# Splitting of the weights into high and low fp32r parts in the first tile: shared out anew among the Scalar, Vector and GpSimd engines

A Trainium2 kernel in raw Bass, reviewed for correctness before it was run.

## The reference

~~~python
import numpy as np
import jax
import jax.numpy as jnp
def _softmax(x, axis=-1):
    return jax.nn.softmax(x, axis=axis)
def _gelu(x):
    return jax.nn.gelu(x, approximate=True)
def _silu(x):
    return jax.nn.silu(x)
def _sigmoid(x):
    return jax.nn.sigmoid(x)
def _layernorm(x, axis=-1, eps=1e-5):
    m = jnp.mean(x, axis=axis, keepdims=True)
    v = jnp.var(x, axis=axis, keepdims=True)
    return (x - m) / jnp.sqrt(v + eps)
def _scatter_add(tgt, idx, src, axis=0):
    return tgt.at[idx].add(src)
def _segment_sum(src, seg, n):
    return jax.ops.segment_sum(src, seg, n)
kernel_name = 'mk_rec_standalone_d1_rec_89bba4'
def setup_inputs(seed: int = 0):
    np.random.seed(seed)
    _w = jnp.asarray
    def _rec_inputs():
        import jax
        import jax.numpy as jnp
        _rk = jax.random.key(seed)
        r_x = -0.000153849 + 1.00027 * jax.random.normal(jax.random.fold_in(_rk, 1), (4096, 24, 64), jnp.float32)
        return r_x
    r_x = _rec_inputs()
    def _L0_rec_setup():
        import jax, jax.numpy as jnp
        import numpy as np
        import itertools
        FIELD_NUM = 24
        def _pair_idx(field_num):
            pairs = np.array(list(itertools.combinations(range(field_num), 2)), dtype=np.int32)
            return (pairs[:, 0], pairs[:, 1])
        key = jax.random.key(seed)
        k1, k2 = jax.random.split(key)
        B, F, E = (4096, FIELD_NUM, 64)
        P = F * (F - 1) // 2
        x = jax.random.normal(k1, (B, F, E), dtype=jnp.float32)
        W = jax.random.normal(k2, (P, E, E), dtype=jnp.float32) * 0.05
        return {'x': x, 'W': W}
    _L0_rec_all = _L0_rec_setup()
    _L0_rec_in = {k: v for k, v in _L0_rec_all.items() if k in ('W', )}
    del _L0_rec_all
    return {
        "r_x": r_x,
        "L0_rec_W": _L0_rec_in["W"],
    }
def reference(r_x, L0_rec_W):
    import jax
    import jax.numpy as jnp
    def _L0_rec_ref(x, W):
        import jax, jax.numpy as jnp
        import numpy as np
        import itertools
        FIELD_NUM = 24
        def _pair_idx(field_num):
            pairs = np.array(list(itertools.combinations(range(field_num), 2)), dtype=np.int32)
            return (pairs[:, 0], pairs[:, 1])
        i_idx, j_idx = _pair_idx(x.shape[1])
        xi = x[:, i_idx, :]
        xj = x[:, j_idx, :]
        return jnp.einsum('bpe,pef->bpf', xi, W) * xj
    y = _L0_rec_ref(r_x, L0_rec_W)
    return y
_drawn_inputs = setup_inputs
def setup_inputs(seed=0):
    import zlib
    import numpy as np
    out = dict(_drawn_inputs(seed))
    spreads = {}
    factors = {}
    for name, (base, spread) in spreads.items():
        noise = np.random.default_rng([zlib.crc32(name.encode()), seed]).standard_normal(out[name].shape)
        drawn = base * np.exp(spread * noise) if base else spread * noise
        out[name] = jnp.asarray(drawn.astype(out[name].dtype))
    for name, factor in factors.items():
        out[name] = (out[name] * factor).astype(out[name].dtype)
    return out
~~~

## The kernel before

This version passed the check below.

~~~python
import concourse.bass as bass
from concourse import mybir
from contextlib import ExitStack
P = 128
BANK = 512
SLOT_BANKS = 2
SLOTS = 4
def pairwise_bilinear(nc, x, w, out):
    fp32 = mybir.dt.float32
    fp32r = mybir.dt.float32r
    ALU = mybir.AluOpType
    B, F, E = x.shape
    TILES = B // P
    LAST = TILES // 2 - 1
    FIELDS = F - 1
    PAIRS = F * (F - 1) // 2
    FIRST_PAIR = [i * (2 * F - i - 1) // 2 for i in range(F)]
    BANK_PAIRS = BANK // E
    SLOT_PAIRS = SLOT_BANKS * BANK_PAIRS
    def pair_cols(i0, i1):
        return slice(FIRST_PAIR[i0] * E, FIRST_PAIR[i1] * E)
    products = []
    for i in range(FIELDS):
        partners = F - 1 - i
        n = -(-partners // SLOT_PAIRS)
        cut = [partners * c // n for c in range(n + 1)]
        products += [(i, a, b - a) for a, b in zip(cut, cut[1:])]
    PRODUCTS = len(products)
    GROUP_FIELDS = SLOT_BANKS * BANK // (2 * P)
    GROUPS = [(f, min(f + GROUP_FIELDS, FIELDS)) for f in range(0, FIELDS, GROUP_FIELDS)]
    AHEAD_AFTER = [9, 11, 13, 15, 19, FIELDS - 1]
    OWN_BEFORE = [0, 1, 2, 3, 4, 4]
    def plan(first, last):
        uses = []
        for i in range(FIELDS):
            if first:
                uses += [("own", g) for g in range(len(GROUPS)) if OWN_BEFORE[g] == i]
            uses += [("product", n) for n, piece in enumerate(products) if piece[0] == i]
            if not last:
                uses += [("ahead", g) for g in range(len(GROUPS)) if AHEAD_AFTER[g] == i]
        skew = -len(uses) if first else 0
        holder = {}
        if not first:
            for u, (kind, n) in enumerate(STEADY_USES):
                holder[u % SLOTS] = (kind, n, -1)
        planned = []
        for u, (kind, n) in enumerate(uses):
            slot = (u + skew) % SLOTS
            planned.append((kind, n, slot, holder.get(slot)))
            holder[slot] = (kind, n, 0)
        return planned
    STEADY_USES = [(kind, n) for kind, n, _, _ in [
        u for i in range(FIELDS) for u in
        [("product", n, 0, 0) for n, piece in enumerate(products) if piece[0] == i]
        + [("ahead", g, 0, 0) for g in range(len(GROUPS)) if AHEAD_AFTER[g] == i]]]
    assert len(STEADY_USES) % SLOTS == 0
    CHUNKS = [(0, 2), (2, 4), (4, 6), (6, 8), (8, 10), (10, 12), (12, 15), (15, FIELDS)]
    chunk_start = [min(n for n, piece in enumerate(products) if piece[0] >= i0) for i0, _ in CHUNKS]
    chunk_end = chunk_start[1:] + [PRODUCTS]
    W_PARTS = [(0, 1), (1, 2)] + CHUNKS[1:]
    W_LOW_ON_VECTOR = 3
    x_tiles = x.rearrange("(c h p) f e -> c h p (f e)", h=2, p=P)
    out_tiles = out.rearrange("(c h p) q e -> c h p (q e)", h=2, p=P)
    w_cols = w.rearrange("e q f -> e (q f)")
    with ExitStack() as ctx:
        def sb(name, shape, dt=fp32):
            return ctx.enter_context(nc.sbuf_tensor(name, shape, dt))
        def sem(name):
            return ctx.enter_context(nc.semaphore(name))
        w_split = sb("w_split", [P, PAIRS * E], fp32r)
        x_sb = [sb(f"x_sb{h}", [P, F * E]) for h in range(2)]
        x_split = sb("x_split", [P, FIELDS, 3, E], fp32r)
        xt_sb = sb("xt_sb", [P, FIELDS, 2, P], fp32r)
        out_sb = sb("out_sb", [P, PAIRS * E])
        identity = sb("identity", [P, P])
        slots = [ctx.enter_context(nc.psum_tensor(f"slot{s}", [P, SLOT_BANKS * BANK], fp32)) for s in range(SLOTS)]
        zeroed = sem("zeroed")
        identity_ready = sem("identity_ready")
        w_loaded = [sem(f"w_loaded{n}") for n in range(len(W_PARTS))]
        w_high_ready = sem("w_high_ready")
        w_ready = [sem(f"w_ready{n}") for n in range(len(W_PARTS))]
        x_loaded = [sem(f"x_loaded{h}") for h in range(2)]
        x_high_ready = sem("x_high_ready")
        x_split_ready = sem("x_split_ready")
        transposes_ready = sem("transposes_ready")
        xt_ready = sem("xt_ready")
        product_ready = sem("product_ready")
        scaled = sem("scaled")
        stored = [sem(f"stored{c}") for c in range(len(CHUNKS))]
        block = ctx.enter_context(nc.Block())
        X0_PARTS = [GROUPS[0], (GROUPS[0][1], FIELDS)]
        def splits(tile):
            return tile + len(X0_PARTS)
        def all_couples(eng, couple_of_tiles):
            couple_of_tiles(0, True, False)
            with eng.Fori(1, LAST) as c:
                couple_of_tiles(c, False, False)
            couple_of_tiles(LAST, False, True)
        def plan_of(h, first, last):
            return plan(first and h == 0, last and h == 1)
        @block.sync
        def _(sp):
            for n, (i0, i1) in enumerate(W_PARTS):
                cols = pair_cols(i0, i1)
                sp.dma_start(out_sb[0:E, cols], w_cols[:, cols]).then_inc(w_loaded[n], 16)
            def store(c, first, last):
                for h in range(2):
                    for n, (i0, i1) in enumerate(CHUNKS):
                        sp.wait_ge(scaled, (c * 2 + h) * PRODUCTS + chunk_end[n])
                        cols = pair_cols(i0, i1)
                        sp.dma_start(out_tiles[c, h, :, cols], out_sb[:, cols]).then_inc(stored[n], 16)
            all_couples(sp, store)
            for n in range(len(CHUNKS)):
                sp.wait_ge(stored[n], 16 * TILES)
        @block.scalar
        def _(act):
            act.dma_start(x_sb[0][:], x_tiles[0, 0]).then_inc(x_loaded[0], 16)
            act.dma_start(x_sb[1][:], x_tiles[0, 1]).then_inc(x_loaded[1], 16)
            def x_high(h, i0, i1):
                n = i1 - i0
                nc.scalar.copy(x_split[:, i0:i1, 0:3:2, :],
                               x_sb[h][:, i0 * E:i1 * E].rearrange("p (i o e) -> p i o e", o=1, e=E)
                               .to_broadcast([P, n, 2, E])).then_inc(x_high_ready, 1)
            def w_high(n):
                act.wait_ge(w_loaded[n], 16)
                cols = pair_cols(*W_PARTS[n])
                nc.scalar.copy(w_split[0:E, cols], out_sb[0:E, cols]).then_inc(w_high_ready, 1)
            def evacuate(tile, g, slot):
                i0, i1 = GROUPS[g]
                act.wait_ge(transposes_ready, tile * len(GROUPS) + g + 1)
                nc.scalar.copy(xt_sb[:, i0:i1].rearrange("p i v b -> p (i v b)"),
                               slots[slot][:, 0:(i1 - i0) * 2 * P]).then_inc(xt_ready, 1)
            def couple(c, first, last):
                for h in range(2):
                    tile = c * 2 + h
                    if first and h == 0:
                        own = [(n, slot) for kind, n, slot, _ in plan_of(h, first, last) if kind == "own"]
                        act.wait_ge(x_loaded[0], 16)
                        x_high(0, *X0_PARTS[0])
                        w_high(0)
                        x_high(0, *X0_PARTS[1])
                        for part in range(1, len(W_PARTS)):
                            if part <= len(own):
                                evacuate(0, *own[part - 1])
                            w_high(part)
                        act.wait_ge(transposes_ready, len(GROUPS))
                        act.wait_ge(x_loaded[1], 16)
                        x_high(1, 0, FIELDS)
                    for kind, n, slot, _ in plan_of(h, first, last):
                        if kind == "ahead":
                            evacuate(tile + 1, n, slot)
                    if not last:
                        act.wait_ge(scaled, (tile + 1) * PRODUCTS)
                        act.dma_start(x_sb[h][:], x_tiles[c + 1, h]).then_inc(x_loaded[h], 16)
                        act.wait_ge(x_loaded[h], 16 * (c + 2))
                        x_high(h, 0, FIELDS)
            all_couples(act, couple)
        @block.gpsimd
        def _(pool):
            nc.gpsimd.memset(identity[:], 0.0).then_inc(zeroed, 1)
            pool.wait_ge(zeroed, 1)
            nc.gpsimd.affine_select(out=identity[:], in_=identity[:], compare_op=ALU.not_equal, fill=1.0, base=0,
                                    pattern=[[-1, P]], channel_multiplier=1).then_inc(identity_ready, 1)
            def x_low(h, i0, i1):
                nc.gpsimd.tensor_tensor(x_split[:, i0:i1, 1, :],
                                        x_sb[h][:, i0 * E:i1 * E].rearrange("p (i e) -> p i e", e=E),
                                        x_split[:, i0:i1, 0, :], ALU.subtract).then_inc(x_split_ready, 1)
            for n, fields in enumerate(X0_PARTS):
                pool.wait_ge(x_high_ready, n + 1)
                x_low(0, *fields)
            pool.wait_ge(x_split_ready, len(X0_PARTS))
            for n in range(W_LOW_ON_VECTOR, len(W_PARTS)):
                pool.wait_ge(w_high_ready, n + 1)
                cols = pair_cols(*W_PARTS[n])
                nc.gpsimd.tensor_tensor(w_split[E:2 * E, cols], out_sb[0:E, cols], w_split[0:E, cols],
                                        ALU.subtract).then_inc(w_ready[n], 1)
            pool.wait_ge(w_ready[-1], 1)
            pool.wait_ge(x_high_ready, splits(1))
            x_low(1, 0, FIELDS)
            with pool.Fori(1, LAST + 1) as c:
                for h in range(2):
                    pool.wait_ge(x_high_ready, splits(c * 2 + h))
                    x_low(h, 0, FIELDS)
        @block.tensor
        def _(pe):
            def transposes(h, g, slot):
                i0, i1 = GROUPS[g]
                for i in range(i0, i1):
                    for v in range(2):
                        at = ((i - i0) * 2 + v) * P
                        done = nc.tensor.transpose(slots[slot][:, at:at + P],
                                                   x_split[:, i, v:v + 2, :].rearrange("p v e -> p (v e)").bitcast(fp32),
                                                   identity[:])
                done.then_inc(transposes_ready, 1)
            def product(n, slot):
                i, j0, jn = products[n]
                for v in range(2):
                    for a in range(0, jn, BANK_PAIRS):
                        b = min(a + BANK_PAIRS, jn)
                        q = FIRST_PAIR[i] + j0
                        done = nc.tensor.matmul(slots[slot][:, a * E:b * E], xt_sb[:, i, v, :],
                                                w_split[:, (q + a) * E:(q + b) * E], start=(v == 0), stop=(v == 1))
                done.then_inc(product_ready, 1)
            def couple(c, first, last):
                for h in range(2):
                    tile = c * 2 + h
                    for kind, n, slot, before in plan_of(h, first, last):
                        if before:
                            old, m, back = before
                            if old == "product":
                                pe.wait_ge(scaled, (tile + back) * PRODUCTS + m + 1)
                            else:
                                pe.wait_ge(xt_ready, (tile + back + (old == "ahead")) * len(GROUPS) + m + 1)
                        if kind == "product":
                            i, j0, _ = products[n]
                            if j0 == 0 and i in [i0 for i0, _ in GROUPS]:
                                pe.wait_ge(xt_ready, tile * len(GROUPS) + i // GROUP_FIELDS + 1)
                            if first and h == 0 and j0 == 0 and i in [i0 for i0, _ in W_PARTS]:
                                pe.wait_ge(w_ready[[i0 for i0, _ in W_PARTS].index(i)], 1)
                            product(n, slot)
                        elif kind == "own":
                            if n == 0:
                                pe.wait_ge(identity_ready, 1)
                            if n < len(X0_PARTS):
                                pe.wait_ge(x_split_ready, n + 1)
                            transposes(0, n, slot)
                        else:
                            if n == 0:
                                pe.wait_ge(x_split_ready, splits(tile + 1))
                            transposes(1 - h, n, slot)
            all_couples(pe, couple)
        @block.vector
        def _(dve):
            for n in range(W_LOW_ON_VECTOR):
                dve.wait_ge(w_high_ready, n + 1)
                cols = pair_cols(*W_PARTS[n])
                nc.vector.tensor_tensor(w_split[E:2 * E, cols], out_sb[0:E, cols], w_split[0:E, cols],
                                        ALU.subtract).then_inc(w_ready[n], 1)
            def couple(c, first, last):
                for h in range(2):
                    tile = c * 2 + h
                    dve.wait_ge(x_loaded[h], 16 * (c + 1))
                    for kind, n, slot, _ in plan_of(h, first, last):
                        if kind != "product":
                            continue
                        i, j0, jn = products[n]
                        if n in chunk_start and not (first and h == 0):
                            dve.wait_ge(stored[chunk_start.index(n)], 16 * tile)
                        dve.wait_ge(product_ready, tile * PRODUCTS + n + 1)
                        o = (FIRST_PAIR[i] + j0) * E
                        xj = (i + 1 + j0) * E
                        nc.vector.tensor_tensor(out_sb[:, o:o + jn * E], slots[slot][:, 0:jn * E],
                                                x_sb[h][:, xj:xj + jn * E], ALU.mult).then_inc(scaled, 1)
            all_couples(dve, couple)
def kernel(r_x, L0_rec_W):
    import numpy as np
    import concourse.bacc as bacc
    from concourse.bass_utils import run_bass_kernel_spmd
    x = np.ascontiguousarray(r_x)
    w = np.ascontiguousarray(np.transpose(L0_rec_W, (1, 0, 2)))
    B, F, E = x.shape
    fp32 = mybir.dt.float32
    nc = bacc.Bacc("TRN2", target_bir_lowering=False, num_devices=1)
    x_dram = nc.dram_tensor("x_dram", x.shape, fp32, kind="ExternalInput").ap()
    w_dram = nc.dram_tensor("w_dram", w.shape, fp32, kind="ExternalInput").ap()
    out_dram = nc.dram_tensor("out_dram", (B, F * (F - 1) // 2, E), fp32, kind="ExternalOutput").ap()
    pairwise_bilinear(nc, x_dram, w_dram, out_dram)
    result = run_bass_kernel_spmd(nc, [{"x_dram": x, "w_dram": w}], core_ids=[0])
    return result.results[0]["out_dram"]
~~~

## The change

The change shortens the start-up, in which the weights staged in `out_sb` are split into an fp32r high part and a low remainder. The Vector engine now does both halves of parts 0, 1, 3 and 5 just ahead of the products of fields 0, 1 and 4. The Scalar and GpSimd engines do parts 2, 4, 6, 7 and 8, interleaved with evacuating the first transposes and splitting the second tile of x. The Vector engine also puts off its wait for x until its first product, so it can work on weights while x is still arriving.

~~~diff
--- before.py
+++ after.py
@@ -57,9 +57,10 @@
     CHUNKS = [(0, 2), (2, 4), (4, 6), (6, 8), (8, 10), (10, 12), (12, 15), (15, FIELDS)]
     chunk_start = [min(n for n, piece in enumerate(products) if piece[0] >= i0) for i0, _ in CHUNKS]
     chunk_end = chunk_start[1:] + [PRODUCTS]
     W_PARTS = [(0, 1), (1, 2)] + CHUNKS[1:]
-    W_LOW_ON_VECTOR = 3
+    W_ON_VECTOR = {0: [0, 1], 1: [3], 4: [5]}
+    W_ON_OTHERS = [n for n in range(len(W_PARTS)) if n not in sum(W_ON_VECTOR.values(), [])]
     x_tiles = x.rearrange("(c h p) f e -> c h p (f e)", h=2, p=P)
     out_tiles = out.rearrange("(c h p) q e -> c h p (q e)", h=2, p=P)
     w_cols = w.rearrange("e q f -> e (q f)")
     with ExitStack() as ctx:
@@ -77,8 +78,9 @@
         zeroed = sem("zeroed")
         identity_ready = sem("identity_ready")
         w_loaded = [sem(f"w_loaded{n}") for n in range(len(W_PARTS))]
         w_high_ready = sem("w_high_ready")
+        w_high_vector = sem("w_high_vector")
         w_ready = [sem(f"w_ready{n}") for n in range(len(W_PARTS))]
         x_loaded = [sem(f"x_loaded{h}") for h in range(2)]
         x_high_ready = sem("x_high_ready")
         x_split_ready = sem("x_split_ready")
@@ -136,17 +138,20 @@
                     if first and h == 0:
                         own = [(n, slot) for kind, n, slot, _ in plan_of(h, first, last) if kind == "own"]
                         act.wait_ge(x_loaded[0], 16)
                         x_high(0, *X0_PARTS[0])
-                        w_high(0)
                         x_high(0, *X0_PARTS[1])
-                        for part in range(1, len(W_PARTS)):
-                            if part <= len(own):
-                                evacuate(0, *own[part - 1])
-                            w_high(part)
-                        act.wait_ge(transposes_ready, len(GROUPS))
+                        w_high(W_ON_OTHERS[0])
+                        for n, slot in own[:2]:
+                            evacuate(0, n, slot)
+                        w_high(W_ON_OTHERS[1])
+                        for n, slot in own[2:]:
+                            evacuate(0, n, slot)
+                        w_high(W_ON_OTHERS[2])
                         act.wait_ge(x_loaded[1], 16)
                         x_high(1, 0, FIELDS)
+                        for n in W_ON_OTHERS[3:]:
+                            w_high(n)
                     for kind, n, slot, _ in plan_of(h, first, last):
                         if kind == "ahead":
                             evacuate(tile + 1, n, slot)
                     if not last:
@@ -167,17 +172,24 @@
                                         x_split[:, i0:i1, 0, :], ALU.subtract).then_inc(x_split_ready, 1)
             for n, fields in enumerate(X0_PARTS):
                 pool.wait_ge(x_high_ready, n + 1)
                 x_low(0, *fields)
-            pool.wait_ge(x_split_ready, len(X0_PARTS))
-            for n in range(W_LOW_ON_VECTOR, len(W_PARTS)):
-                pool.wait_ge(w_high_ready, n + 1)
+            def w_low(k):
+                n = W_ON_OTHERS[k]
+                pool.wait_ge(w_high_ready, k + 1)
                 cols = pair_cols(*W_PARTS[n])
                 nc.gpsimd.tensor_tensor(w_split[E:2 * E, cols], out_sb[0:E, cols], w_split[0:E, cols],
                                         ALU.subtract).then_inc(w_ready[n], 1)
-            pool.wait_ge(w_ready[-1], 1)
+            pool.wait_ge(x_split_ready, len(X0_PARTS))
+            for k in range(3):
+                w_low(k)
+            pool.wait_ge(w_ready[W_ON_OTHERS[2]], 1)
             pool.wait_ge(x_high_ready, splits(1))
             x_low(1, 0, FIELDS)
+            pool.wait_ge(x_split_ready, splits(1))
+            for k in range(3, len(W_ON_OTHERS)):
+                w_low(k)
+            pool.wait_ge(w_ready[W_ON_OTHERS[-1]], 1)
             with pool.Fori(1, LAST + 1) as c:
                 for h in range(2):
                     pool.wait_ge(x_high_ready, splits(c * 2 + h))
                     x_low(h, 0, FIELDS)
@@ -230,23 +242,29 @@
                             transposes(1 - h, n, slot)
             all_couples(pe, couple)
         @block.vector
         def _(dve):
-            for n in range(W_LOW_ON_VECTOR):
-                dve.wait_ge(w_high_ready, n + 1)
+            def split_w(n):
+                dve.wait_ge(w_loaded[n], 16)
                 cols = pair_cols(*W_PARTS[n])
+                nc.vector.tensor_copy(w_split[0:E, cols], out_sb[0:E, cols]).then_inc(w_high_vector, 1)
+                dve.wait_ge(w_high_vector, sum(W_ON_VECTOR.values(), []).index(n) + 1)
                 nc.vector.tensor_tensor(w_split[E:2 * E, cols], out_sb[0:E, cols], w_split[0:E, cols],
                                         ALU.subtract).then_inc(w_ready[n], 1)
             def couple(c, first, last):
                 for h in range(2):
                     tile = c * 2 + h
-                    dve.wait_ge(x_loaded[h], 16 * (c + 1))
                     for kind, n, slot, _ in plan_of(h, first, last):
                         if kind != "product":
                             continue
                         i, j0, jn = products[n]
+                        if first and h == 0 and j0 == 0:
+                            for part in W_ON_VECTOR.get(i, []):
+                                split_w(part)
                         if n in chunk_start and not (first and h == 0):
                             dve.wait_ge(stored[chunk_start.index(n)], 16 * tile)
+                        if n == 0:
+                            dve.wait_ge(x_loaded[h], 16 * (c + 1))
                         dve.wait_ge(product_ready, tile * PRODUCTS + n + 1)
                         o = (FIRST_PAIR[i] + j0) * E
                         xj = (i + 1 + j0) * E
                         nc.vector.tensor_tensor(out_sb[:, o:o + jn * E], slots[slot][:, 0:jn * E],
~~~

## The check

The check is the build for the chip, then a run in the instruction-level simulator with its race detector on. The run must end, and the outputs must be finite and agree with the reference within bounds. The ways it can end:

A. it passes
B. a data race: two accesses to the same memory (SBUF, PSUM or DRAM) that nothing orders, a PSUM bank conflict among them
C. a semaphore race: a wait that different increments can meet, or an increment or clear that is not ordered with a wait and can change what the wait sees
D. deadlock or hang: instructions wait on each other for ever, whether the build finds the cycle, the simulator stops, or the run times out
E. NaN or inf turns up in an output or on the way
F. wrong values: finite, but they differ from the reference by more than the check allows
G. a read of memory that was never written or still holds another tile's data, or an access out of bounds
H. the build refuses the kernel: no space, an operand or instruction that the hardware rules do not allow, or a check of the builder such as low-precision accumulation
I. the chip stops the program with an error

## The review, before the run

Sizes: 23 fields, 30 products per tile, 6 transpose groups, 9 weight parts. `W_ON_VECTOR` flattens to [0, 1, 3, 5], so `W_ON_OTHERS` is [2, 4, 6, 7, 8].

**Staging in `out_sb`, overwritten by products (highest risk).** The columns of part p are read by `tensor_copy` or `w_high`, then by the subtraction, and later written by the Vector products.
- Only the subtraction raises `w_ready[p]`. It has itself waited for the high copy, through `w_high_vector` or `w_high_ready`.
- PE waits on `w_ready` at the first product of each part, and Vector waits on `product_ready` before it writes. Every staging read therefore precedes the overwrite, on either route.
- `w_loaded[n]` is waited on by whichever engine makes the high copy.

**`w_split` read after write on Vector.** The copy raises `w_high_vector`, and the next line waits for index + 1 in [0, 1, 3, 5], so 1 to 4 in issue order. Pipelining alone is not relied on.

**`w_high_ready` counts.** Scalar issues parts 2, 4, 6, 7, 8, giving 1 to 5. GpSimd waits `k + 1` for the same list in the same order. Each `w_ready[n]` gets exactly one increment, from one engine.

**Dropped `transposes_ready` wait.** `x_high(1, …)` overwrites `x_split`, which the tile 0 transposes read. `evacuate(0, 5, …)` already waits for 0·6 + 5 + 1 = 6 and precedes it, so the order holds. It also covers the first `x_low` reads, since PE waited for `x_split_ready` 2 before group 1. `x_low(1)` follows `x_high_ready` 3, which is `splits(1)`.

**Deadlock, first tile.**
- Scalar's first evacuation sits behind `w_high(2)`, which needs only a DMA.
- Product 0 needs `w_ready[0]` from Vector and `xt_ready` 1. Vector makes parts 0 and 1 with waits only on DMAs and its own copies.
- Scalar must evacuate groups 2 to 5 before `w_high(6)`. In PE order group 5 comes after product 7, which needs parts 0 to 2 only. Group 4 reuses product 5's slot (`scaled` 6) and group 5 reuses group 3's slot (`xt_ready` 4), both reachable.
- Part 3 is needed at field 4 and made before field 1's product. Part 5 is needed at field 8 and made before field 4's.
- Part 4 is needed at field 6, and Scalar copies it after the second evacuation. Part 6 is needed at field 10.
- Ahead group 0, after field 9, needs `x_split_ready` 3. GpSimd reaches that after part 6, which needs no product past field 4.
- Parts 7 and 8 are needed at fields 12 and 15. Scalar copies them before any ahead evacuation, and once groups 0 to 5 are evacuated neither copy waits further on PE. No cycle is found.

**Moved `x_loaded` wait.** Products run in order and `n == 0` is the first in every tile, so the wait still precedes every read of `x_sb[h]`. The next load needs `scaled` at `(tile + 1) * PRODUCTS`, so no later increment can meet it early.

**PSUM.** `plan` and the slot waits are untouched. Scalar still evacuates groups 0 to 5 in order, so the `xt_ready` counts hold. Each slot keeps its own two banks.

**GpSimd ordering.** Waits on `w_ready[6]`, `x_split_ready` 3 and `w_ready[8]` separate the blocks. The loop counts from `splits(2)` are unchanged.

**Operands.** Both inputs of the new Vector subtraction start at partition 0, in one quadrant as before. The largest Vector part is 37·64 = 2368 columns. One extra semaphore is harmless.

**Numerics; the place that deserves the least trust.** The high copy for four parts moves from a Scalar copy to a Vector `tensor_copy` with an fp32r output. If that copy did not round as the matmul expects, the low part would be zero and those parts would lose accuracy. Vector already wrote fp32r `w_split` through `tensor_tensor`, and the remainder is taken from the value actually stored, so any rounding is compensated.

Chances: A 93%, B 1.5%, C 1%, D 1%, E 0.3%, F 1.2%, G 0.5%, H 1.2%, I 0.3%.

Forecast: A

## The result

The version passed the check.

## Which parts matter

Each of these was run through the same check:

- the change without its part at lines 177 to 180 (from `pool.wait_ge(w_ready[-1], 1)`) of the kernel before: deadlocked ("DeadlockException: Deadlock detected! / simulate(): machine quiescent with 64 timeline(s) still parked — deadlock: /   core 0 I-1837: parked on SemWait { wait: SyncWait { sync_type: semaphore, id: 128, ant_name: Some("product_ready"), wait_mode: sem_ge_imm, wait_value: Some(5), wait_reg: None }, receive_overhead_ns: 7 }")

## Why

**Every weight part still has one producer.** PE stops at `pe.wait_ge(w_ready[[i0 for i0, _ in W_PARTS].index(i)], 1)` before the first product of each part. `W_ON_VECTOR` holds parts 0, 1, 3 and 5. `W_ON_OTHERS` is computed as the remainder: 2, 4, 6, 7 and 8. GpSimd calls `w_low(k)` for k = 0, 1, 2 and then for 3 and 4, so all nine `w_ready` semaphores are raised.

**The left-out run confirms this from the other side.** Without the part at lines 177 to 180, `w_low` is still defined but both loops that call it are gone. The old line `pool.wait_ge(w_ready[-1], 1)` stays.
- In PE order, fields 0 and 1 give products 0 to 3, whose weights are parts 0 and 1, both from Vector. Product 4 opens field 2 and, after the wait for its slot (`xt_ready` 2), waits for `w_ready[2]`.
- In Vector order, the multiply of product 4 stands behind `dve.wait_ge(product_ready, tile * PRODUCTS + n + 1)`, which in tile 0 is 0·30 + 4 + 1 = 5.
- Vector therefore waits for PE, and PE waits for an increment that no instruction makes. The message shows that `product_ready` wait at value 5. The PE and GpSimd waits are read from the code, since they are not printed.

So this was a missing producer, not a cycle. The run does not test the order of the two GpSimd loops around `x_low(1, 0, FIELDS)`.

**Vector must make its parts early enough in its own order.** PE needs part 3 at field 4 and part 5 at field 8. Vector makes them before the multiplies of fields 1 and 4. Moving part 3 to key 5 would put it behind field 4's multiply, whose product waits for part 3: a real cycle (not run).

**Staging and products share `out_sb`.** The subtraction reads `out_sb` and then raises `w_ready[n]`. PE waits for that, and Vector multiplies into those columns only after `product_ready`. Raising `w_ready` from the high copy instead would let PE use an unwritten low half (not run).

**High half before low half.** On Vector, `w_high_vector` orders the copy before the subtraction, with counts 1 to 4 in the order 0, 1, 3, 5. On Scalar and GpSimd, `w_high_ready` counts positions in `W_ON_OTHERS`, and the wait is `k + 1`. Keeping the old `n + 1` would ask for 3 before part 2. Scalar's third high copy comes after evacuating group 3, which PE transposes only after product 4, so that too would be a cycle (not run).

**Second x tile.** Scalar no longer waits for `len(GROUPS)` transposes explicitly. `evacuate(0, n, slot)` for group 5 waits for 6 and comes before `x_high(1, 0, FIELDS)`, so `x_split` is not overwritten early.

**Loads of x.** The `x_loaded` wait now sits under `if n == 0:`. Product 0 is the first Vector product in every tile, so it still precedes every Vector read of `x_sb[h]`; Scalar keeps its own `x_loaded` waits, and GpSimd reads after `x_high_ready`.

The pass does not show whether the start-up became shorter, or how much numerical margin is left.

## On a chip

The Trainium skill's page "SBUF — State Buffer" says that a Vector instruction with two SBUF inputs, or one in a 2-port mode, blocks against a GpSimd instruction that reads SBUF, so the new split may overlap less than it seems; that concerns time, not correctness. Whether the chip rounds Vector's fp32r `tensor_copy` as the simulator does is settled by nothing shown.

## The review in hindsight

The review was right. The step that decided it was matching each part to its producer and to the field that needs it, for example "Part 3 is needed at field 4 and made before field 1's product." With "`W_ON_OTHERS` is [2, 4, 6, 7, 8]" and one increment per `w_ready[n]`, that rules out the kind of hang the left-out run shows.

The check on the dropped `transposes_ready` wait was also done properly: the review found the wait for 6 inside the last evacuation and did not assume that the line was redundant.

Its least trusted place was numerics, and that did not fail. The argument that the remainder is taken from the value actually stored fits the code, but it does not cover the case the review itself named, a copy that does not round, and the run gives no error size. No other flaw stands out.

## What to carry to other kernels

When work is dealt out anew among engines, list every semaphore wait of a consumer and find the issued instructions whose increments bring the semaphore to the awaited value; a helper that is defined but not called leaves the consumer parked, as the left-out run shows. For each producer that also consumes, check that in its own program order it makes the item before it waits on anything that needs the item. When a Vector instruction reads what the Vector instruction just before it wrote, put a semaphore between them: the Trainium skill's page "VectorE: DVE Perf Modes" reports stale reads between such consecutive instructions without one.
